# A change to a kernel

A Trainium2 kernel in raw Bass. Each change is traced through the code before it is run; then its result is given, and at the end why.

## The inputs

From the reference program:

~~~python
kernel_name = 'mk_gnn_preln_d1_gnn_r8_49c34e'
_drawn_inputs = setup_inputs
def setup_inputs(seed: int=0):
    np.random.seed(seed)
    _w = jnp.asarray
    def _rec_inputs():
        import jax
        import jax.numpy as jnp
        _gk = jax.random.key(seed)
        x = -0.000202 + 1 * jax.random.normal(jax.random.fold_in(_gk, 1), (12500, 128), jnp.float32)
        _s = jax.random.randint(jax.random.fold_in(_gk, 2), (200000,), 0, 12500, jnp.int32)
        _d = jax.random.randint(jax.random.fold_in(_gk, 3), (200000,), 0, 12500, jnp.int32)
        _loop = jnp.arange(12500, dtype=jnp.int32)
        src = jnp.concatenate([_s, _d, _loop])
        dst = jnp.concatenate([_d, _s, _loop])
        _o = jnp.argsort(dst, stable=True)
        src = src[_o]
        dst = dst[_o]
        edge_attr_64 = 0.000155561 + 1.00019 * jax.random.normal(jax.random.fold_in(_gk, 11), (412500, 64), jnp.float32)
        return (x, src, dst, edge_attr_64)
    x, src, dst, edge_attr_64 = _rec_inputs()
    def _L0_gnn_setup():
        import jax, jax.numpy as jnp
        import numpy as np
        N_NODES, N_EDGES = (6250, 75000)
        NODE_DIM, EDGE_DIM = (128, 64)
        H, HD = (4, 32)
        key = jax.random.key(seed)
        k = jax.random.split(key, 6)
        node_features = jax.random.normal(k[0], (N_NODES, NODE_DIM), jnp.float32)
        edge_indices = jax.random.randint(k[1], (2, N_EDGES), 0, N_NODES, jnp.int32)
        edge_features = jax.random.normal(k[2], (N_EDGES, EDGE_DIM), jnp.float32)
        W_node = jax.random.normal(k[3], (H * HD, NODE_DIM), jnp.float32) / np.sqrt(NODE_DIM).astype(np.float32)
        W_edge = jax.random.normal(k[4], (H * HD, EDGE_DIM), jnp.float32) / np.sqrt(EDGE_DIM).astype(np.float32)
        a = jax.random.normal(k[5], (H, 3 * HD), jnp.float32)
        return {'node_features': node_features, 'edge_indices': edge_indices, 'edge_features': edge_features, 'W_node': W_node, 'W_edge': W_edge, 'a': a}
    _L0_gnn_all = _L0_gnn_setup()
    _L0_gnn_in = {k: v for k, v in _L0_gnn_all.items() if k in ('W_node', 'W_edge', 'a')}
    del _L0_gnn_all
    return {'x': x, 'src': src, 'dst': dst, 'edge_attr_64': edge_attr_64, 'L0_gnn_W_node': _L0_gnn_in['W_node'], 'L0_gnn_W_edge': _L0_gnn_in['W_edge'], 'L0_gnn_a': _L0_gnn_in['a']}
def setup_inputs(seed=0):
    import zlib
    import numpy as np
    out = dict(_drawn_inputs(seed))
    spreads = {}
    factors = {}
    for name, (base, spread) in spreads.items():
        noise = np.random.default_rng([zlib.crc32(name.encode()), seed]).standard_normal(out[name].shape)
        drawn = base * np.exp(spread * noise) if base else spread * noise
        out[name] = jnp.asarray(drawn.astype(out[name].dtype))
    for name, factor in factors.items():
        out[name] = (out[name] * factor).astype(out[name].dtype)
    return out
~~~

## The kernel

This version passes the check below. Parts that the changes do not touch are left out, as marked.

~~~python
import concourse.bass as bass
from concourse import mybir
from contextlib import ExitStack
P = 128
N = 12500
E = 412500
D = 128
H = 4
HD = 32
K = 64
W = 98
NP = P * W
T = 3224
KB = 13
BLOCKS = T // KB
PAIRS2 = BLOCKS // 2
SLOTS = 4
HB = HD + 1
VAL = H * HB
ROW = VAL + H
COL = KB + 1
CL = 512
CE = P * T // CL
SENTINEL = 16000
BIG = 2.0 ** 126
EPS = 1e-5
NG = 7
STEPS = W // NG
UN = 8
ITERS = BLOCKS // UN
RING = 8
SINGLES = (2, 5, 8)
SINGLE_JOBS = {7: [(0, 0, 16, 12), (2, 104, 14, 10)], 0: [(0, 28, 30, 22)], 1: [(0, 80, 27, 21)], 2: [(1, 0, 25, 19)], 3: [(1, 44, 25, 19)], 4: [(1, 88, 23, 17)], 5: [(2, 0, 30, 22)], 6: [(2, 52, 30, 22)]}
PIECES = 8
PT = T // PIECES
def graph_attention_kernel(nc, x, x_t, src, dstf, dst16, lasts, ends, first, single, ea, w_node, w_node_t, a_blk, we2,
                           ident_c, centre_c, cols_c, out):
    fp32, bf16, i32, i16 = mybir.dt.float32, mybir.dt.bfloat16, mybir.dt.int32, mybir.dt.int16
    ALU = mybir.AluOpType
    ACT = mybir.ActivationFunctionType
    ds = bass.ds
    rows = nc.dram_tensor("rows_scratch", [NP, ROW], fp32).ap()
    tnode_d = nc.dram_tensor("tnode_scratch", [NP, H], fp32).ap()
    rest_d = nc.dram_tensor("rest_scratch", [NP, 1], fp32).ap()
    tdst_d = nc.dram_tensor("tdst_scratch", [P * T + NP, H], fp32).ap()
    state_d = nc.dram_tensor("state_scratch", [P * T + 1, ROW], fp32).ap()
    ctx = ExitStack()
    with ctx:
        def sb(name, shape, dt):
            return ctx.enter_context(nc.sbuf_tensor(name, shape, dt))
        def ps(name, cols):
            return ctx.enter_context(nc.psum_tensor(name, [P, cols], fp32))
        def sem(name):
            return ctx.enter_context(nc.semaphore(name))
        big = sb("big", [P, T * H], fp32)
        td = big[:, :].rearrange("p (t h) -> p t h", h=H)
        hT = big[:, 0:NP]
        xr = big[:, 0:NP].rearrange("p (w d) -> p w d", d=D)
        idx = sb("idx", [P, 2, SLOTS * KB], i32)
        sidx = sb("sidx", [1, len(SINGLES), P], i32)
        slots = sb("slots", [P, SLOTS * KB, ROW], fp32)
        V = sb("V", [P, 2, ROW * COL], fp32)
        R = sb("R", [P, 2, KB, ROW], fp32)
        eab = sb("eab", [P, 2, KB * P], fp32)
        pen = sb("pen", [P, BLOCKS, H, COL], bf16)
        pen_a = sb("pen_a", [P, T], bf16)
        att = sb("att", [P, H * COL], fp32)
        z = sb("z", [P, H * KB], fp32)
        z2 = sb("z2", [P, H * KB], fp32)
        dm = sb("dm", [P, H * KB], fp32)
        D1 = sb("D1", [P, 2, H * KB], fp32)
        D2 = sb("D2", [P, 2, H * COL], fp32)
        w_att = sb("w_att", [P, 2 * H], fp32)
        w_ext = sb("w_ext", [P, D + 2 * H], fp32)
        w_raw = sb("w_raw", [P, D], fp32)
        we_raw = sb("we_raw", [P, 2 * K], fp32)
        a_sb = sb("a_sb", [P, 3 * H], fp32)
        ident = sb("ident", [P, P], fp32)
        centre = sb("centre", [P, P], fp32)
        cols = sb("cols", [P, W + 4], fp32)
# ... lines 81 to 83 left out
        chunk_i = sb("chunk_i", [P, W + 1], i32)
        within = sb("within", [P, W + 1], fp32)
        cnt = sb("cnt", [P, W + 1], fp32)
        deg = sb("deg", [P, W], fp32)
        none_f = sb("none_f", [P, W], fp32)
        pick = sb("pick", [P, W], fp32)
        put_i = sb("put_i", [P, W], i32)
# ... lines 91 to 93 left out
        rstd = sb("rstd", [P, W], fp32)
        std = sb("std", [P, W], fp32)
        var_s = sb("var_s", [P, W], fp32)
# ... lines 97 to 121 left out
        A = ps("A", 2048)
        ps_ae = [ps("ae0", 512), ps("ae1", 512)]
        ps_w = ps("wexp", 512)
        ps_x = ps("extra", 512)
# ... lines 126 to 129 left out
        WE = D + 2 * H
# ... lines 131 to 135 left out
        half_done, w_done, w_copied, consts = sem("half_done"), sem("w_done"), sem("w_copied"), sem("consts")
        centre_done, squared, var_done, var_copied, std_done, projected, rows_ready = (
            sem("centre_done"), sem("squared"), sem("var_done"), sem("var_copied"), sem("std_done"),
            sem("projected"), sem("rows_ready"))
        rows_stored = [sem(f"rows_stored{k}") for k in range(2)]
        chunk_ready, chunk_dma, chunk_used = sem("chunk_ready"), [sem(f"chunk_dma{k}") for k in range(RING)], sem("chunk_used")
        put_ready, tnode_stored, scattered, rest_ready, rest_stored = (
            sem("put_ready"), sem("tnode_stored"), sem("scattered"), sem("rest_ready"), sem("rest_stored"))
# ... lines 144 to 147 left out
        ea_dma = [sem(f"ea_dma{k}") for k in range(2)]
        gather_dma = [sem(f"gather_dma{k}") for k in range(SLOTS)]
        sidx_dma = [sem(f"sidx_dma{k}") for k in range(len(SINGLES))]
        row_dma = {(k, m, e): sem(f"row_dma_{e}{k}_{m}") for k, jobs in SINGLE_JOBS.items() for m, _, _, _ in jobs
                   for e in ("sp", "act")}
        sidx_taken, single_turn = sem("sidx_taken"), sem("single_turn")
        store_dma = [sem(f"store_dma{k}") for k in range(2)]
        ae_done, logits_done, d_ready, w_ready, a_ready, val_done, scanned, copied = (
            sem("ae_done"), sem("logits_done"), sem("d_ready"), sem("w_ready"), sem("a_ready"), sem("val_done"),
            sem("scanned"), sem("copied"))
        end_packed, end_t, mf_done, fac_done, sf_done, end_back, fix_gather, fix_max, fix_exp, fix_ready, fix_dma = (
            sem("end_packed"), sem("end_t"), sem("mf_done"), sem("fac_done"), sem("sf_done"), sem("end_back"),
            sem("fix_gather"), sem("fix_max"), sem("fix_exp"), sem("fix_ready"), sem("fix_dma"))
        get_dma = [sem(f"get_dma{k}") for k in range(STEPS)]
        slots_taken = sem("slots_taken")
        em_done, group_done, stored = sem("em_done"), sem("group_done"), sem("stored")
        x_again = [sem(f"x_again{k}") for k in range(STEPS // 2)]
        block = ctx.enter_context(nc.Block())
        def after(eng, s, v):
            if not (isinstance(v, int) and v <= 0):
                eng.wait_ge(s, v)
        def by_single(i):
            return (i % UN in SINGLES or (i and i + UN in [a + i - i % UN for a in SINGLES])) and i > 0
        def pool_steps(i):
            return KB - 1 if by_single(i) else KB
        def gathered(it, q):
            s = q % SLOTS
            lap = sum(pool_steps(UN + b) for b in range(UN) if b % SLOTS == s)
            done = sum(pool_steps(b) for b in range(q + 1) if b % SLOTS == s)
            if isinstance(it, int) and it == 0:
                return 16 * done
            one = sum(pool_steps(UN + b) for b in range(q + 1) if b % SLOTS == s)
            zero = sum(pool_steps(b) for b in range(UN) if b % SLOTS == s)
            return it * (16 * lap) + 16 * (zero + one - lap)
        def single_rows(eng, m, p0, n, done):
            slot = SINGLES[m] % SLOTS
            for a in range(p0, p0 + n, 16):
                b = min(a + 16, p0 + n)
                _, at = nc.values_load_multi_w_load_instructions(
                    sidx[0:1, m, a:b], engines=(eng.engine,), min_val=0, max_val=NP - 1,
                    skip_runtime_bounds_check_because="node numbers of the input")
                for j in range(b - a):
                    eng.dma_start(slots[a + j:a + j + 1, slot * KB + KB - 1, :], rows[ds(at[j], 1), :]).then_inc(done, 16)
        def late(it, m, q):
            return isinstance(it, int) and (it + (1 if SINGLES[m] <= q else 0)) * UN + SINGLES[m] >= EB
        def single_lap(it, m, q):
            return it + (1 if SINGLES[m] <= q else 0)
        def loop(eng, body):
            for q in range(UN):
                body(0, q)
            with eng.Fori(1, ITERS - 1) as it:
                for q in range(UN):
                    body(it, q)
            for q in range(UN):
                body(ITERS - 1, q)
        EB = ITERS * UN
# ... lines 204 to 206 left out
        def tail_views():
            f = {}
            o = 0
            def take(n, parts=P):
                nonlocal o
                a = v_tail[0:parts, o:o + n]
                o += n
                return a
            f["pk"], f["pm"] = take(VAL), take(VAL)
            f["pw"], f["mk"] = take(P), take(P)
            f["mf"], f["e1"], f["e2"], f["sf"] = take(P + 1), take(P), take(P), take(P + 1)
            f["nm"] = take(P)
            assert o <= ROW * COL
            r0 = R[:, 0, :, :].rearrange("p a b -> p (a b)")
            q = 0
            def more(n, parts=P):
                nonlocal q
                a = r0[0:parts, q:q + n]
                q += n
                return a
            f["mf4"], f["g1"], f["g2"], f["sf4"] = more(P + 1, H), more(P, H), more(P, H), more(P + 1, H)
            f["cf"] = more(ROW)
            f["fx"] = more(3 * H)
            f["em"] = [more(NG * H).rearrange("p (w h) -> p w h", h=H) for _ in range(2)]
            f["tmp"] = more(VAL)
            f["den"] = more(H)
            f["dg"] = more(NG * H)
            assert q <= KB * ROW
            return f
        @block.sync
        def _(sp):
            sp.dma_start(last_b[:, :], lasts.broadcast_to([P, CL])).then_inc(loaded_lasts, 16)
            sp.dma_start(cols[:, :], cols_c).then_inc(loaded_lasts, 16)
            for a, b in ((w_raw, w_node), (we_raw, we2), (a_sb, a_blk), (centre, centre_c), (ident, ident_c)):
                sp.dma_start(a[:, :], b).then_inc(loaded_w, 16)
# ... lines 242 to 245 left out
            sp.dma_start(ends_s[:, :], ends).then_inc(loaded_ends, 16)
            sp.dma_start(first_i[:, :], first).then_inc(loaded_ends, 16)
            sp.wait_ge(zeroed, 1)
            sp.dma_start(state_d[P * T:P * T + 1, :], zero_row[:, :]).then_inc(zero_stored, 16)
            td_rows = tdst_d[0:P * T, :].rearrange("(p t) h -> p (t h)", p=P)
            sp.dma_start(idx[:, 0, :], src[:, 0:SLOTS * KB]).then_inc(idx_dma[0], 16)
            for m in range(len(SINGLES)):
                sp.dma_start(sidx[:, m, :], single[:, m * P:(m + 1) * P]).then_inc(sidx_dma[m], 16)
            sp.wait_ge(filled, 1)
            for k in range(H):
                sp.wait_ge(centre_done, 8 + k)
                sp.dma_start(td_rows[:, k * T:(k + 1) * T], fill).then_inc(tdst_filled, 16)
            for g in range(STEPS):
                sp.wait_ge(rows_ready, g + 1)
                sp.dma_start(rows.rearrange("(p w) r -> p w r", p=P)[:, g * NG:(g + 1) * NG, :], row_t[g % 2]).then_inc(rows_stored[g % 2], 16)
                if g == 6:
                    sp.wait_ge(tdst_filled, 64)
                    for d in range(2):
                        sp.dma_start(eab[:, d, :], ea[d * P:(d + 1) * P, :]).then_inc(ea_dma[d], 16)
            sp.dma_start(tnode_d.rearrange("(p w) h -> p (w h)", p=P), tnode[:, :, :].rearrange("p w h -> p (w h)")).then_inc(tnode_stored, 16)
            sp.wait_ge(rest_ready, 1)
            sp.dma_start(rest_d.rearrange("(p w) a -> p (w a)", p=P), rest[:, :]).then_inc(rest_stored, 16)
            sp.wait_ge(scattered, 16 * W)
            for k in range(PIECES):
                a, b = k * PT * H, (k + 1) * PT * H
                sp.dma_start(big[:, a:b], td_rows[:, a:b]).then_inc(td_dma[k], 16)
            for k in range(2):
                sp.wait_ge(rows_stored[k], 16 * (STEPS // 2))
            for m in range(len(SINGLES)):
                sp.wait_ge(sidx_dma[m], 16)
            sp.sem_inc(single_turn, 1)
            for q in range(UN):
                for m, p0, n, _ in SINGLE_JOBS.get(q, ()):
# ... lines 279 to 281 left out
            def store(b, k):
                sp.wait_ge(copied, b + 1)
                sp.dma_start(state_rows[:, ds(b * (KB * ROW), KB * ROW)], R[:, k, :, :].rearrange("p t r -> p (t r)")).then_inc(store_dma[k], 16)
            def body(it, q):
                i = it * UN + q
# ... lines 287 to 293 left out
                if q % 2 == 0:
                    d = it * (UN // 2) + q // 2
                    sp.wait_ge(ae_done, d + 1)
                    sp.dma_start(eab[:, q // 2 % 2, :], ea[ds(d * P + 2 * P, P), :]).then_inc(ea_dma[q // 2 % 2], 16)
                if not (isinstance(i, int) and i == 0):
                    store(i - 1, 1 - q % 2)
                for m, p0, n, _ in SINGLE_JOBS.get(q, ()):
                    if not late(it, m, q):
                        lap = single_lap(it, m, q)
                        sp.wait_ge(sidx_dma[m], lap * 16 + 16)
                        after(sp, val_done, lap * UN + SINGLES[m] - SLOTS + 1)
                        sp.sem_inc(single_turn, 1)
                        single_rows(sp, m, p0, n, row_dma[q, m, "sp"])
                for m, a in enumerate(SINGLES):
                    if q == a % UN:
                        lap = it + 1 if a < UN else it
                        if not (isinstance(it, int) and (lap * UN + a >= EB or lap == 0)):
                            after(sp, sidx_taken, lap * len(SINGLES) - len(SINGLES) + m + 1)
                            sp.dma_start(sidx[:, m, :], single[:, ds(lap * (len(SINGLES) * P) + m * P, P)]).then_inc(sidx_dma[m], 16)
            loop(sp, body)
            store(EB - 1, 1)
            sp.wait_ge(d_ready, EB)
            for m in range(STEPS // 2):
                a, b = m * 2 * NG, (m + 1) * 2 * NG
                sp.dma_start(xr[:, a:b, :], x.rearrange("(p w) d -> p w d", p=P)[:, a:b, :]).then_inc(x_again[m], 16)
            o = out[0:NP, :].rearrange("(p w) d -> p w d", p=P)
            for g in range(STEPS):
                sp.wait_ge(group_done, g + 1)
                sp.dma_start(o[:, g * NG:(g + 1) * NG, :], xr[:, g * NG:(g + 1) * NG, :]).then_inc(stored, 16)
            sp.wait_ge(stored, 16 * STEPS)
            sp.wait_ge(fix_dma, 16)
        @block.gpsimd
        def _(pool):
            def gather(buf, table, index, done):
                pool.indirect_dma_start(buf, None, table, bass.IndirectOffsetOnAxis(ap=index, axis=0)).then_inc(done, 16)
            def scatter(table, index, buf, done):
                pool.indirect_dma_start(table, bass.IndirectOffsetOnAxis(ap=index, axis=0), buf, None).then_inc(done, 16)
            nc.gpsimd.memset(minus_half[:, :], -0.5)
            pool.drain()
            pool.wait_ge(loaded_lasts, 32)
            nc.gpsimd.tensor_tensor(half_n[:, :], cols[:, 0:W + 1], minus_half[:, 0:1].broadcast_to([P, W + 1]), ALU.add).then_inc(half_done, 1)
            for k in range(W + 1):
                if k % 9 == 0:
                    pool.wait_ge(chunk_ready, k // 9 + 1)
                if k >= RING:
                    pool.wait_ge(chunk_used, k - RING + 1)
                gather(ring[:, k % RING, :], dst16[:, :], chunk_i[:, k:k + 1], chunk_dma[k % RING])
            pool.wait_ge(tdst_filled, 64)
            pool.wait_ge(put_ready, 1)
            for g in range(STEPS):
                pool.wait_ge(rows_ready, g + 1)
                for n in range(NG):
                    k = g * NG + n
                    scatter(tdst_d[:, :], put_i[:, k:k + 1], tnode[:, k, :], scattered)
            pool.wait_ge(loaded_ends, 32)
            pool.wait_ge(tnode_stored, 16)
            gather(t_first[:, :], tnode_d[:, :], first_i[:, 0:1], first_dma)
            for k in range(2):
                pool.wait_ge(rows_stored[k], 16 * (STEPS // 2))
            def body(it, q):
                s = q % SLOTS
                if s == 0:
                    pool.wait_ge(idx_dma[q // SLOTS], it * 16 + 16)
                after(pool, val_done, it * UN + q - SLOTS + 1)
                pool.sem_inc(slots_taken, 1)
                i = it * UN + q
                for j in range(pool_steps(i if isinstance(i, int) else UN + q)):
                    gather(slots[:, s * KB + j, :], rows[:, :], idx[:, q // SLOTS, s * KB + j:s * KB + j + 1], gather_dma[s])
# ... lines 362 to 377 left out
            pool.wait_ge(fix_ready, 1)
            pool.wait_ge(stored, 16 * STEPS)
            scatter(out[:, :], fix_i[:, 0:1], x_first[:, :], fix_dma)
        @block.scalar
        def _(act):
            act.wait_ge(half_done, 1)
            act.wait_ge(loaded_lasts, 32)
            def count_chunks(m):
                for k in range(9 * m, 9 * m + 9):
                    nc.scalar.activation(junk_a[k % 9], last_b[:, :], ACT.Sign, bias=half_n[:, k:k + 1], scale=-1.0, accum_out=sgn[:, k:k + 1])
                act.drain()
                nc.scalar.activation(chunk_i[:, 9 * m:9 * m + 9], sgn[:, 9 * m:9 * m + 9], ACT.Copy, bias=CL / 2.0, scale=0.5).then_inc(chunk_ready, 1)
            def copy_weights():
                act.wait_ge(w_done, 1)
                act.wait_ge(consts, 1)
                nc.scalar.copy(w_ext[:, D:D + 2 * H], ps_x[:, 128:128 + 2 * H])
                nc.scalar.copy(w_att[0:K, 0:H], ps_x[0:K, 256:256 + H])
                nc.scalar.copy(w_att[K:2 * K, H:2 * H], ps_x[K:2 * K, 256:256 + H]).then_inc(w_copied, 1)
            def node_step(g):
                act.wait_ge(centre_done, g + 1)
                after(act, var_done, g - 1)
                nc.scalar.activation(sq[g % 2], centred[g % 2], ACT.Square)
                nc.scalar.activation(hT[:, g * NG * P:(g + 1) * NG * P], centred[g % 2], ACT.Relu).then_inc(squared, 1)
            def deviation(part):
                a, b = part * W // 2, (part + 1) * W // 2
                act.wait_ge(var_copied, part + 1)
                nc.scalar.activation(std[:, a:b], var_s[:, a:b], ACT.Sqrt).then_inc(std_done, 1)
            count_chunks(0)
            copy_weights()
# ... lines 407 to 438 left out
            def copy_state(b, k, it, q):
                if isinstance(b, int):
                    after(act, store_dma[k], 16 * (b // 2))
                else:
                    after(act, store_dma[k], it * (8 * UN) + 16 * ((q - 1) // 2))
                nc.scalar.copy(R[:, k, :, :], vcols(k)[:, :, 1:COL].rearrange("p c t -> p t c")).then_inc(copied, 1)
# ... lines 445 to 464 left out
            for g in range(STEPS):
                act.wait_ge(get_dma[g], 16 * NG)
                after(act, group_done, g - 1)
                k = g * NG % 49
                nc.scalar.activation(f["em"][g % 2], slots[:, k:k + NG, VAL:ROW], ACT.Exp, scale=-1.0).then_inc(em_done, 1)
        @block.vector
        def _(dve):
# ... lines 472 to 474 left out
            nc.vector.memset(w_att[:, :], 0.0)
            nc.vector.memset(D2[:, :, :], -BIG)
            nc.vector.memset(att[:, :], 0.0)
            for k in range(2):
                nc.vector.memset(row_t[k], 1.0)
            dve.drain().then_inc(filled, 1)
            dve.sem_inc(zeroed, 1)
            dve.sem_inc(consts, 1)
            def count_within(k):
                dve.wait_ge(chunk_dma[k % RING], 16 * (k // RING + 1))
                nc.vector.tensor_scalar(junk_v[k % RING], ring[:, k % RING, :], cols[:, k:k + 1], None, ALU.is_lt, ALU.add,
                                        accum_out=within[:, k:k + 1]).then_inc(chunk_used, 1)
            def variance(part):
                a, b = part * W // 2, (part + 1) * W // 2
                dve.wait_ge(var_done, 7 * (part + 1))
                nc.vector.tensor_scalar(var_s[:, a:b], var_p[part], 1.0 / D, EPS, ALU.mult, ALU.add).then_inc(var_copied, 1)
            def project_copy(g):
                dve.wait_ge(projected, g + 1)
                after(dve, rows_stored[g % 2], 16 * (g // 2))
                for a, b, bank in proj:
                    v = bank[:, 0:(b - a) * WE].rearrange("p (w r) -> p w r", r=WE)
                    r = rstd[:, g * NG + a:g * NG + b]
                    nc.vector.tensor_tensor(
                        row_t[g % 2][:, a:b, 0:VAL].rearrange("p w (h v) -> p w h v", h=H)[:, :, :, 0:HD],
                        v[:, :, 0:D].rearrange("p w (h v) -> p w h v", h=H),
                        r.rearrange("p (w a b) -> p w a b", a=1, b=1).broadcast_to([P, b - a, H, HD]), ALU.mult)
                    rb = r.rearrange("p (w a) -> p w a", a=1).broadcast_to([P, b - a, H])
                    nc.vector.tensor_tensor(row_t[g % 2][:, a:b, VAL:ROW], v[:, :, D:D + H], rb, ALU.mult)
                    last = nc.vector.tensor_tensor(tnode[:, g * NG + a:g * NG + b, :], v[:, :, D + H:WE], rb, ALU.mult)
                last.then_inc(rows_ready, 1)
            dve.wait_ge(loaded_lasts, 32)
            for k in range(W + 1):
                if k % RING == 0:
                    dve.drain()
                count_within(k)
                if k == 60:
                    dve.wait_ge(loaded_dst, 16)
                    nc.vector.tensor_tensor(pen_a[:, 1:T], dst_s[:, 1:T], dst_s[:, 0:T - 1], ALU.is_equal)
                    nc.vector.memset(pen_a[:, 0:1], 0.0)
                    dve.drain()
                    nc.vector.tensor_scalar(pen_a[:, :], pen_a[:, :], 2.0 * BIG, -BIG, ALU.mult, ALU.add).then_inc(pen_a_done, 1)
                if k == 80:
                    variance(0)
                if k == 93:
                    variance(1)
            dve.drain()
            nc.vector.tensor_copy(cnt[:, :], chunk_i[:, :])
            dve.drain()
            nc.vector.scalar_tensor_tensor(cnt[:, :], cnt[:, :], float(CE), within[:, :], ALU.mult, ALU.add)
            dve.drain()
            nc.vector.tensor_tensor(deg[:, :], cnt[:, 1:W + 1], cnt[:, 0:W], ALU.subtract)
            nc.vector.scalar_tensor_tensor(pick[:, :], cols[:, 0:W], float(P * T), cnt[:, 0:W], ALU.add, ALU.subtract)
            dve.drain()
            nc.vector.tensor_scalar(none_f[:, :], deg[:, :], 0.0, None, ALU.is_equal)
            nc.vector.tensor_scalar(rest[:, :], deg[:, :], -1.0, float(E), ALU.mult, ALU.add).then_inc(rest_ready, 1)
            dve.drain()
            nc.vector.tensor_tensor(pick[:, :], pick[:, :], none_f[:, :], ALU.mult)
            dve.drain()
            nc.vector.tensor_tensor(put_i[:, :], pick[:, :], cnt[:, 0:W], ALU.add).then_inc(put_ready, 1)
            dve.drain()
            nc.vector.tensor_scalar(pick[:, :], cnt[:, 1:W + 1], -1.0, float(P * T + 1), ALU.mult, ALU.add)
            dve.drain()
            nc.vector.tensor_tensor(pick[:, :], pick[:, :], none_f[:, :], ALU.mult)
            dve.drain()
            nc.vector.scalar_tensor_tensor(get_i[:, :], cnt[:, 1:W + 1], -1.0, pick[:, :], ALU.add, ALU.add)
            dve.wait_ge(std_done, 2)
            nc.vector.reciprocal(rstd[:, :], std[:, :])
            dve.drain()
            nc.vector.tensor_tensor(std[:, :], rstd[:, :], rstd[:, :], ALU.mult)
            dve.drain()
            nc.vector.tensor_tensor(std[:, :], std[:, :], var_s[:, :], ALU.mult)
            dve.drain()
            nc.vector.tensor_scalar(std[:, :], std[:, :], -0.5, 1.5, ALU.mult, ALU.add)
            dve.drain()
            nc.vector.tensor_tensor(rstd[:, :], rstd[:, :], std[:, :], ALU.mult)
            dve.drain()
            for g in range(STEPS):
                project_copy(g)
            nc.vector.memset(pen[:, :, :, 0:1], -BIG).then_inc(pen_set, 1)
            dve.wait_ge(loaded_ends, 32)
            nc.vector.tensor_scalar(junk_w, dst_s, ends_s[:, 1:2], None, ALU.is_equal, ALU.add, accum_out=flag[:, 4:5])
            nc.vector.tensor_tensor(flag[:, 0:1], ends_s[:, 0:1], ends_s[:, 1:2], ALU.is_equal)
            nc.vector.tensor_tensor(flag[:, 1:2], ends_s[:, 1:2], ends_s[:, 2:3], ALU.is_equal)
            nc.vector.tensor_tensor(flag[:, 2:3], ends_s[:, 2:3], ends_s[:, 3:4], ALU.is_equal)
# ... lines 559 to 569 left out
            dve.drain()
            nc.vector.tensor_tensor(fix_i[:, :], flag[:, 7:8], cols[:, W + 2:W + 3], ALU.add).then_inc(flags_done, 1)
            def targets(k):
                dve.wait_ge(td_dma[k], 16)
                a, b = k * PT, (k + 1) * PT
                if k == 0:
                    dve.wait_ge(first_dma, 16)
                    nc.vector.tensor_copy(td[:, 0, :], t_first[:, :])
                    dve.drain()
                for h in range(H):
                    nc.vector.tensor_tensor_scan(td[:, a:b, h], pen_a[:, a:b], td[:, a:b, h],
                                                 td[:, a - 1, h:h + 1] if k else -BIG, ALU.min, ALU.max)
            def logits(it, q):
                i = it * UN + q
                v = q % 2
                s = q % SLOTS
                dve.wait_ge(gather_dma[s], gathered(it, q))
                if by_single(i if isinstance(i, int) else UN + q):
                    for k, jobs in SINGLE_JOBS.items():
                        for m, _, n_sp, n_act in jobs:
                            if SINGLES[m] % UN == q:
                                lap = it if SINGLES[m] < UN else it - 1
                                dve.wait_ge(row_dma[k, m, "sp"], lap * (16 * n_sp) + 16 * n_sp)
                                dve.wait_ge(row_dma[k, m, "act"], lap * (16 * n_act) + 16 * n_act)
                nc.vector.tensor_tensor(hk(z[:, :]), slots[:, s * KB:(s + 1) * KB, VAL:ROW].rearrange("p t h -> p h t"),
                                        td[:, ds(i * KB, KB), :].rearrange("p t h -> p h t"), ALU.add)
                dve.drain()
                if v == 0:
                    dve.wait_ge(ae_done, it * (UN // 2) + q // 2 + 1)
                nc.vector.tensor_tensor(hk(z2[:, :]), hk(z[:, :]),
                                        ps_ae[q // 2 % 2][:, v * H * KB:(v + 1) * H * KB].rearrange("p (t h) -> p h t", h=H),
                                        ALU.add).then_inc(logits_done, 1)
                dve.drain()
                nc.vector.scalar_tensor_tensor(hk(att[:, :])[:, :, 1:COL], hk(z2[:, :]), 0.2, hk(z2[:, :]), ALU.mult, ALU.max)
                dve.drain()
                after(dve, copied, i - 1)
                nc.vector.tensor_tensor_scan(mcols(v), pen[:, ds(i, 1), :, :].rearrange("p a h t -> p (a h t)"), att[:, :], 0.0, ALU.min, ALU.max)
                dve.drain()
# ... lines 608 to 612 left out
                nc.vector.scalar_tensor_tensor(hk(D2[:, v, :])[:, :, 1:COL], pen[:, ds(i, 1), :, 1:COL].rearrange("p a h t -> p (a h) t"),
                                               -BIG, hk(dm[:, :]), ALU.add, ALU.add)
                dve.drain().then_inc(d_ready, 1)
            def sums(b, k, s, fresh):
                dve.wait_ge(w_ready, b + 1)
# ... lines 618 to 632 left out
            def body(it, q):
                first_block = isinstance(it, int) and it == 0 and q == 0
                logits(it, q)
                if isinstance(it, int) and it == 0 and q < PIECES - 1:
                    targets(q + 1)
                if not first_block:
                    sums(it * UN + q - 1, 1 - q % 2, (q - 1) % SLOTS, isinstance(it, int) and it == 0 and q == 1)
# ... lines 640 to 733 left out
        def _(pe):
# ... lines 735 to 739 left out
            def centring(g):
                pe.wait_ge(loaded_x[g], 16)
                after(pe, squared, g - 1)
                for a, b in ((0, 512), (512, NG * P)):
                    last = mm(centred[g % 2][:, a:b], centre[:, :], hT[:, g * NG * P + a:g * NG * P + b], start=True, stop=True)
                last.then_inc(centre_done, 1)
            centring(0)
            pe.wait_ge(w_copied, 1)
            for g in range(STEPS):
# ... lines 749 to 751 left out
                for n in range(NG):
                    last = mm(var_p[g // 7][:, g % 7 * NG + n:g % 7 * NG + n + 1], sq[g % 2][:, n * P:(n + 1) * P], ones[:, :], start=True, stop=True)
                last.then_inc(var_done, 1)
            pe.wait_ge(var_copied, 2)
            for g in range(STEPS):
                after(pe, rows_ready, g)
                for a, b, bank in proj:
                    for n in range(a, b):
                        last = mm(bank[:, (n - a) * WE:(n - a + 1) * WE], hT[:, (g * NG + n) * P:(g * NG + n + 1) * P], w_ext[:, :],
                                  start=True, stop=True)
                last.then_inc(projected, 1)
            pe.wait_ge(rows_ready, STEPS)
            def body(it, q):
                if q % 2 == 0:
                    k = q // 2 % 2
                    pe.wait_ge(ea_dma[k], it * 32 + 16 * (q // 4 + 1))
                    after(pe, logits_done, it * UN + q - 2)
                    for n in range(KB):
                        last = mm(ps_ae[k][:, n * 2 * H:(n + 1) * 2 * H], eab[:, k, n * P:(n + 1) * P], w_att[:, :], start=True, stop=True)
                    last.then_inc(ae_done, 1)
            loop(pe, body)
            f = tail_views()
            pe.wait_ge(end_packed, 1)
            tp(ps_ae[0][:, 0:P], f["pk"][:, 0:D], ident[:, :])
            tp(ps_ae[0][:, P:2 * P], f["pm"][:, 0:D], ident[:, :])
            mm(ps_ae[0][:, 2 * P:3 * P], f["pw"], ident[:, :], start=True, stop=True)
            tp(ps_ae[1][0:H, 0:P], f["pk"][:, D:VAL], ident[:, :])
            tp(ps_ae[1][0:H, P:2 * P], f["pm"][:, D:VAL], ident[:, :]).then_inc(end_t, 1)
            pe.wait_ge(sf_done, 1)
            tp(ps_x[:, 0:D], f["sf"][:, 0:P], ident[:, :])
            tp(ps_x[:, D:VAL], f["sf4"][:, 0:P], ident[0:H, 0:H])
            tp(ps_x[:, VAL:ROW], f["mf4"][:, 0:P], ident[0:H, 0:H]).then_inc(end_back, 1)
def kernel(**inputs):
    import numpy as _np
# ... lines 786 to 811 left out
    single = _np.zeros((ITERS + 1, len(SINGLES), P), _np.int32)
    for it in range(ITERS):
        for m, a in enumerate(SINGLES):
            if it * UN + a < BLOCKS:
                single[it, m] = last_step[:, it * UN + a]
    single = single.reshape(1, -1)
    eap = _np.zeros((P * T, K), f4)
    eap[:E] = ea
    eat = eap.reshape(P, PAIRS2, KB, 2, K).transpose(1, 3, 4, 2, 0).reshape(PAIRS2 * P, KB * P)
    eat = _np.concatenate([eat, _np.zeros((2 * P, KB * P), f4)])
    a_blk = _np.zeros((P, 3 * H), f4)
    for h in range(H):
        for k in range(3):
            a_blk[h * HD:(h + 1) * HD, k * H + h] = att[h, k * HD:(k + 1) * HD]
    cols = _np.zeros((P, W + 4), f4)
# ... lines 827 to 837 left out
    for name, a in given.items():
        a = _np.ascontiguousarray(a)
        arrays[f"in_{name}_dram"] = a
        args.append(nc.dram_tensor(f"in_{name}_dram", a.shape, _mybir.dt.from_np(a.dtype), kind="ExternalInput").ap())
    args.append(nc.dram_tensor("out_0_dram", (NP + P, D), _mybir.dt.float32, kind="ExternalOutput").ap())
# ... lines 843 to 846 left out
~~~

## The check

Each version is built for the chip and then run in the instruction-level simulator with its race detector on. The run must end, and the outputs must be finite and agree with the reference within bounds. A version can fail by a data race, a semaphore race, a deadlock, NaN or inf, wrong values, a read of memory that it has not written, or a refusal by the build. The simulator fills memory that was never written with NaN and refuses most reads of bytes that still belong to an earlier tile. The race detector takes semaphore waits and drains, with what follows from them, as order. Queue order serves between TensorE's matmuls and transposes, except in the row-tile case below; on another engine it does not order a compute instruction's write after an earlier compute instruction's read, whatever the distance. It also counts as data races, when nothing orders them, two engines on one PSUM bank and 32-partition quadrant, reads included; two matmuls from different row tiles of one tiling mode into one bank and quadrant; and two Pool instructions in which different Q7 cores both read or both write the same 16 partitions, the cores being counted from each operand's start partition. A wait on an engine's compute instruction covers its earlier compute instructions. Most reads of SBUF or PSUM bytes last written under another tensor's name are refused, padding included.

## Change 1, to the kernel above

~~~diff
--- before.py
+++ after.py
@@ -33,6 +33,8 @@
 SINGLE_JOBS = {7: [(0, 0, 16, 12), (2, 104, 14, 10)], 0: [(0, 28, 30, 22)], 1: [(0, 80, 27, 21)], 2: [(1, 0, 25, 19)], 3: [(1, 44, 25, 19)], 4: [(1, 88, 23, 17)], 5: [(2, 0, 30, 22)], 6: [(2, 52, 30, 22)]}
 PIECES = 8
 PT = T // PIECES
+Q = 32
+GW = P + Q
 def graph_attention_kernel(nc, x, x_t, src, dstf, dst16, lasts, ends, first, single, ea, w_node, w_node_t, a_blk, we2,
                            ident_c, centre_c, cols_c, out):
     fp32, bf16, i32, i16 = mybir.dt.float32, mybir.dt.bfloat16, mybir.dt.int32, mybir.dt.int16
@@ -43,6 +45,7 @@
     tnode_d = nc.dram_tensor("tnode_scratch", [NP, H], fp32).ap()
     rest_d = nc.dram_tensor("rest_scratch", [NP, 1], fp32).ap()
     tdst_d = nc.dram_tensor("tdst_scratch", [P * T + NP, H], fp32).ap()
+    at_d = nc.dram_tensor("at_scratch", [1, (ITERS + 1) * len(SINGLES) * P], i32).ap()
     state_d = nc.dram_tensor("state_scratch", [P * T + 1, ROW], fp32).ap()
     ctx = ExitStack()
     with ctx:
@@ -57,6 +60,8 @@
         hT = big[:, 0:NP]
         xr = big[:, 0:NP].rearrange("p (w d) -> p w d", d=D)
         idx = sb("idx", [P, 2, SLOTS * KB], i32)
+        s_node = sb("s_node", [P, (ITERS + 1) * len(SINGLES)], i32)
+        s_byte = sb("s_byte", [P, (ITERS + 1) * len(SINGLES)], i32)
         sidx = sb("sidx", [1, len(SINGLES), P], i32)
         slots = sb("slots", [P, SLOTS * KB, ROW], fp32)
         V = sb("V", [P, 2, ROW * COL], fp32)
@@ -70,7 +75,8 @@
         dm = sb("dm", [P, H * KB], fp32)
         D1 = sb("D1", [P, 2, H * KB], fp32)
         D2 = sb("D2", [P, 2, H * COL], fp32)
-        w_att = sb("w_att", [P, 2 * H], fp32)
+        w_att = sb("w_att", [P, 4 * GW], fp32)
+        ae_t = sb("ae_t", [P, KB * Q], fp32)
         w_ext = sb("w_ext", [P, D + 2 * H], fp32)
         w_raw = sb("w_raw", [P, D], fp32)
         we_raw = sb("we_raw", [P, 2 * K], fp32)
@@ -151,9 +157,10 @@
         row_dma = {(k, m, e): sem(f"row_dma_{e}{k}_{m}") for k, jobs in SINGLE_JOBS.items() for m, _, _, _ in jobs
                    for e in ("sp", "act")}
         sidx_taken, single_turn = sem("sidx_taken"), sem("single_turn")
+        nodes_loaded, bytes_ready, bytes_stored = sem("nodes_loaded"), sem("bytes_ready"), sem("bytes_stored")
         store_dma = [sem(f"store_dma{k}") for k in range(2)]
-        ae_done, logits_done, d_ready, w_ready, a_ready, val_done, scanned, copied = (
-            sem("ae_done"), sem("logits_done"), sem("d_ready"), sem("w_ready"), sem("a_ready"), sem("val_done"),
+        ae_done, ae_taken, d_ready, w_ready, a_ready, val_done, scanned, copied = (
+            sem("ae_done"), sem("ae_taken"), sem("d_ready"), sem("w_ready"), sem("a_ready"), sem("val_done"),
             sem("scanned"), sem("copied"))
         end_packed, end_t, mf_done, fac_done, sf_done, end_back, fix_gather, fix_max, fix_exp, fix_ready, fix_dma = (
             sem("end_packed"), sem("end_t"), sem("mf_done"), sem("fac_done"), sem("sf_done"), sem("end_back"),
@@ -179,15 +186,16 @@
             one = sum(pool_steps(UN + b) for b in range(q + 1) if b % SLOTS == s)
             zero = sum(pool_steps(b) for b in range(UN) if b % SLOTS == s)
             return it * (16 * lap) + 16 * (zero + one - lap)
+        row_bytes = rows.rearrange("n r -> (n r)").bitcast(mybir.dt.uint8)
         def single_rows(eng, m, p0, n, done):
             slot = SINGLES[m] % SLOTS
             for a in range(p0, p0 + n, 16):
                 b = min(a + 16, p0 + n)
                 _, at = nc.values_load_multi_w_load_instructions(
-                    sidx[0:1, m, a:b], engines=(eng.engine,), min_val=0, max_val=NP - 1,
-                    skip_runtime_bounds_check_because="node numbers of the input")
+                    sidx[0:1, m, a:b], engines=(eng.engine,), min_val=0, max_val=(NP - 1) * 4 * ROW,
+                    skip_runtime_bounds_check_because="row offsets of node numbers of the input")
                 for j in range(b - a):
-                    eng.dma_start(slots[a + j:a + j + 1, slot * KB + KB - 1, :], rows[ds(at[j], 1), :]).then_inc(done, 16)
+                    eng.dma_start(slots[a + j:a + j + 1, slot * KB + KB - 1, :].bitcast(mybir.dt.uint8), row_bytes[ds(at[j], 4 * ROW)]).then_inc(done, 16)
         def late(it, m, q):
             return isinstance(it, int) and (it + (1 if SINGLES[m] <= q else 0)) * UN + SINGLES[m] >= EB
         def single_lap(it, m, q):
@@ -249,8 +257,7 @@
             sp.dma_start(state_d[P * T:P * T + 1, :], zero_row[:, :]).then_inc(zero_stored, 16)
             td_rows = tdst_d[0:P * T, :].rearrange("(p t) h -> p (t h)", p=P)
             sp.dma_start(idx[:, 0, :], src[:, 0:SLOTS * KB]).then_inc(idx_dma[0], 16)
-            for m in range(len(SINGLES)):
-                sp.dma_start(sidx[:, m, :], single[:, m * P:(m + 1) * P]).then_inc(sidx_dma[m], 16)
+            sp.dma_start(s_node[:, :], single.rearrange("a (p k) -> (a p) k", p=P)).then_inc(nodes_loaded, 16)
             sp.wait_ge(filled, 1)
             for k in range(H):
                 sp.wait_ge(centre_done, 8 + k)
@@ -262,6 +269,8 @@
                     sp.wait_ge(tdst_filled, 64)
                     for d in range(2):
                         sp.dma_start(eab[:, d, :], ea[d * P:(d + 1) * P, :]).then_inc(ea_dma[d], 16)
+            sp.wait_ge(bytes_ready, 1)
+            sp.dma_start(at_d.rearrange("a (p k) -> (a p) k", p=P), s_byte[:, :]).then_inc(bytes_stored, 16)
             sp.dma_start(tnode_d.rearrange("(p w) h -> p (w h)", p=P), tnode[:, :, :].rearrange("p w h -> p (w h)")).then_inc(tnode_stored, 16)
             sp.wait_ge(rest_ready, 1)
             sp.dma_start(rest_d.rearrange("(p w) a -> p (w a)", p=P), rest[:, :]).then_inc(rest_stored, 16)
@@ -269,6 +278,9 @@
             for k in range(PIECES):
                 a, b = k * PT * H, (k + 1) * PT * H
                 sp.dma_start(big[:, a:b], td_rows[:, a:b]).then_inc(td_dma[k], 16)
+            sp.wait_ge(bytes_stored, 16)
+            for m in range(len(SINGLES)):
+                sp.dma_start(sidx[:, m, :], at_d[:, m * P:(m + 1) * P]).then_inc(sidx_dma[m], 16)
             for k in range(2):
                 sp.wait_ge(rows_stored[k], 16 * (STEPS // 2))
             for m in range(len(SINGLES)):
@@ -309,7 +321,7 @@
                         lap = it + 1 if a < UN else it
                         if not (isinstance(it, int) and (lap * UN + a >= EB or lap == 0)):
                             after(sp, sidx_taken, lap * len(SINGLES) - len(SINGLES) + m + 1)
-                            sp.dma_start(sidx[:, m, :], single[:, ds(lap * (len(SINGLES) * P) + m * P, P)]).then_inc(sidx_dma[m], 16)
+                            sp.dma_start(sidx[:, m, :], at_d[:, ds(lap * (len(SINGLES) * P) + m * P, P)]).then_inc(sidx_dma[m], 16)
             loop(sp, body)
             store(EB - 1, 1)
             sp.wait_ge(d_ready, EB)
@@ -339,8 +351,8 @@
                     pool.wait_ge(chunk_used, k - RING + 1)
                 gather(ring[:, k % RING, :], dst16[:, :], chunk_i[:, k:k + 1], chunk_dma[k % RING])
             pool.wait_ge(tdst_filled, 64)
-            pool.wait_ge(put_ready, 1)
-            for g in range(STEPS):
+            for g in range(STEPS):
+                pool.wait_ge(put_ready, 1 if g < STEPS - 1 else 2)
                 pool.wait_ge(rows_ready, g + 1)
                 for n in range(NG):
                     k = g * NG + n
@@ -391,8 +403,10 @@
                 act.wait_ge(w_done, 1)
                 act.wait_ge(consts, 1)
                 nc.scalar.copy(w_ext[:, D:D + 2 * H], ps_x[:, 128:128 + 2 * H])
-                nc.scalar.copy(w_att[0:K, 0:H], ps_x[0:K, 256:256 + H])
-                nc.scalar.copy(w_att[K:2 * K, H:2 * H], ps_x[K:2 * K, 256:256 + H]).then_inc(w_copied, 1)
+                for j in range(2):
+                    last = nc.scalar.copy(w_att[j * K:(j + 1) * K, :].rearrange("p (a c) -> p a c", c=GW)[:, :, j * H:(j + 1) * H],
+                                          ps_x[j * K:(j + 1) * K, 256:256 + H].rearrange("p (a c) -> p a c", a=1).broadcast_to([K, 4, H]))
+                last.then_inc(w_copied, 1)
             def node_step(g):
                 act.wait_ge(centre_done, g + 1)
                 after(act, var_done, g - 1)
@@ -502,6 +516,32 @@
                     nc.vector.tensor_tensor(row_t[g % 2][:, a:b, VAL:ROW], v[:, :, D:D + H], rb, ALU.mult)
                     last = nc.vector.tensor_tensor(tnode[:, g * NG + a:g * NG + b, :], v[:, :, D + H:WE], rb, ALU.mult)
                 last.then_inc(rows_ready, 1)
+            def positions(a, b, c):
+                nc.vector.tensor_copy(cnt[:, c:b + 1], chunk_i[:, c:b + 1])
+                dve.drain()
+                nc.vector.scalar_tensor_tensor(cnt[:, c:b + 1], cnt[:, c:b + 1], float(CE), within[:, c:b + 1], ALU.mult, ALU.add)
+                dve.drain()
+                nc.vector.tensor_tensor(deg[:, a:b], cnt[:, a + 1:b + 1], cnt[:, a:b], ALU.subtract)
+                nc.vector.scalar_tensor_tensor(pick[:, a:b], cols[:, a:b], float(P * T), cnt[:, a:b], ALU.add, ALU.subtract)
+                dve.drain()
+                nc.vector.tensor_scalar(none_f[:, a:b], deg[:, a:b], 0.0, None, ALU.is_equal)
+                dve.drain()
+                nc.vector.tensor_tensor(pick[:, a:b], pick[:, a:b], none_f[:, a:b], ALU.mult)
+                dve.drain()
+                nc.vector.tensor_tensor(put_i[:, a:b], pick[:, a:b], cnt[:, a:b], ALU.add).then_inc(put_ready, 1)
+            def inverse_deviation():
+                dve.wait_ge(std_done, 2)
+                nc.vector.reciprocal(rstd[:, :], std[:, :])
+                dve.drain()
+                nc.vector.tensor_tensor(std[:, :], rstd[:, :], rstd[:, :], ALU.mult)
+                dve.drain()
+                nc.vector.tensor_tensor(std[:, :], std[:, :], var_s[:, :], ALU.mult)
+                dve.drain()
+                nc.vector.tensor_scalar(std[:, :], std[:, :], -0.5, 1.5, ALU.mult, ALU.add)
+                dve.drain()
+                nc.vector.tensor_tensor(rstd[:, :], rstd[:, :], std[:, :], ALU.mult)
+                dve.drain()
+            EARLY = W - NG
             dve.wait_ge(loaded_lasts, 32)
             for k in range(W + 1):
                 if k % RING == 0:
@@ -513,43 +553,30 @@
                     nc.vector.memset(pen_a[:, 0:1], 0.0)
                     dve.drain()
                     nc.vector.tensor_scalar(pen_a[:, :], pen_a[:, :], 2.0 * BIG, -BIG, ALU.mult, ALU.add).then_inc(pen_a_done, 1)
-                if k == 80:
+                if k == 40:
+                    dve.wait_ge(nodes_loaded, 16)
+                    nc.vector.tensor_scalar(s_byte[:, :], s_node[:, :], float(4 * ROW), None, ALU.mult).then_inc(bytes_ready, 1)
+                if k == 72:
                     variance(0)
-                if k == 93:
+                if k == 86:
                     variance(1)
-            dve.drain()
-            nc.vector.tensor_copy(cnt[:, :], chunk_i[:, :])
-            dve.drain()
-            nc.vector.scalar_tensor_tensor(cnt[:, :], cnt[:, :], float(CE), within[:, :], ALU.mult, ALU.add)
-            dve.drain()
-            nc.vector.tensor_tensor(deg[:, :], cnt[:, 1:W + 1], cnt[:, 0:W], ALU.subtract)
-            nc.vector.scalar_tensor_tensor(pick[:, :], cols[:, 0:W], float(P * T), cnt[:, 0:W], ALU.add, ALU.subtract)
-            dve.drain()
-            nc.vector.tensor_scalar(none_f[:, :], deg[:, :], 0.0, None, ALU.is_equal)
+                if k == EARLY + 1:
+                    dve.drain()
+                    positions(0, EARLY, 0)
+                if k == EARLY + 4:
+                    inverse_deviation()
+                if k == EARLY + 6:
+                    project_copy(0)
+            dve.drain()
+            positions(EARLY, W, EARLY + 1)
             nc.vector.tensor_scalar(rest[:, :], deg[:, :], -1.0, float(E), ALU.mult, ALU.add).then_inc(rest_ready, 1)
+            for g in range(1, STEPS):
+                project_copy(g)
+            nc.vector.tensor_scalar(pick[:, :], cnt[:, 1:W + 1], -1.0, float(P * T + 1), ALU.mult, ALU.add)
             dve.drain()
             nc.vector.tensor_tensor(pick[:, :], pick[:, :], none_f[:, :], ALU.mult)
             dve.drain()
-            nc.vector.tensor_tensor(put_i[:, :], pick[:, :], cnt[:, 0:W], ALU.add).then_inc(put_ready, 1)
-            dve.drain()
-            nc.vector.tensor_scalar(pick[:, :], cnt[:, 1:W + 1], -1.0, float(P * T + 1), ALU.mult, ALU.add)
-            dve.drain()
-            nc.vector.tensor_tensor(pick[:, :], pick[:, :], none_f[:, :], ALU.mult)
-            dve.drain()
             nc.vector.scalar_tensor_tensor(get_i[:, :], cnt[:, 1:W + 1], -1.0, pick[:, :], ALU.add, ALU.add)
-            dve.wait_ge(std_done, 2)
-            nc.vector.reciprocal(rstd[:, :], std[:, :])
-            dve.drain()
-            nc.vector.tensor_tensor(std[:, :], rstd[:, :], rstd[:, :], ALU.mult)
-            dve.drain()
-            nc.vector.tensor_tensor(std[:, :], std[:, :], var_s[:, :], ALU.mult)
-            dve.drain()
-            nc.vector.tensor_scalar(std[:, :], std[:, :], -0.5, 1.5, ALU.mult, ALU.add)
-            dve.drain()
-            nc.vector.tensor_tensor(rstd[:, :], rstd[:, :], std[:, :], ALU.mult)
-            dve.drain()
-            for g in range(STEPS):
-                project_copy(g)
             nc.vector.memset(pen[:, :, :, 0:1], -BIG).then_inc(pen_set, 1)
             dve.wait_ge(loaded_ends, 32)
             nc.vector.tensor_scalar(junk_w, dst_s, ends_s[:, 1:2], None, ALU.is_equal, ALU.add, accum_out=flag[:, 4:5])
@@ -583,6 +610,9 @@
                 i = it * UN + q
                 v = q % 2
                 s = q % SLOTS
+                if v == 0:
+                    dve.wait_ge(ae_done, it * (UN // 2) + q // 2 + 1)
+                    nc.vector.transpose(ae_t[:, :], ps_ae[q // 2 % 2][:, 0:KB * Q]).then_inc(ae_taken, 1)
                 dve.wait_ge(gather_dma[s], gathered(it, q))
                 if by_single(i if isinstance(i, int) else UN + q):
                     for k, jobs in SINGLE_JOBS.items():
@@ -594,11 +624,8 @@
                 nc.vector.tensor_tensor(hk(z[:, :]), slots[:, s * KB:(s + 1) * KB, VAL:ROW].rearrange("p t h -> p h t"),
                                         td[:, ds(i * KB, KB), :].rearrange("p t h -> p h t"), ALU.add)
                 dve.drain()
-                if v == 0:
-                    dve.wait_ge(ae_done, it * (UN // 2) + q // 2 + 1)
                 nc.vector.tensor_tensor(hk(z2[:, :]), hk(z[:, :]),
-                                        ps_ae[q // 2 % 2][:, v * H * KB:(v + 1) * H * KB].rearrange("p (t h) -> p h t", h=H),
-                                        ALU.add).then_inc(logits_done, 1)
+                                        ae_t[:, :].rearrange("p (t c) -> p c t", c=Q)[:, v * H:(v + 1) * H, :], ALU.add)
                 dve.drain()
                 nc.vector.scalar_tensor_tensor(hk(att[:, :])[:, :, 1:COL], hk(z2[:, :]), 0.2, hk(z2[:, :]), ALU.mult, ALU.max)
                 dve.drain()
@@ -765,9 +792,10 @@
                 if q % 2 == 0:
                     k = q // 2 % 2
                     pe.wait_ge(ea_dma[k], it * 32 + 16 * (q // 4 + 1))
-                    after(pe, logits_done, it * UN + q - 2)
-                    for n in range(KB):
-                        last = mm(ps_ae[k][:, n * 2 * H:(n + 1) * 2 * H], eab[:, k, n * P:(n + 1) * P], w_att[:, :], start=True, stop=True)
+                    after(pe, ae_taken, it * (UN // 2) + q // 2 - 1)
+                    for a in range(4):
+                        last = mm(ps_ae[k][:, 0:KB * Q], w_att[:, a * P:(a + 1) * P], eab[:, k, a * KB * Q:(a + 1) * KB * Q],
+                                  start=a == 0, stop=a == 3)
                     last.then_inc(ae_done, 1)
             loop(pe, body)
             f = tail_views()
@@ -817,7 +845,7 @@
     single = single.reshape(1, -1)
     eap = _np.zeros((P * T, K), f4)
     eap[:E] = ea
-    eat = eap.reshape(P, PAIRS2, KB, 2, K).transpose(1, 3, 4, 2, 0).reshape(PAIRS2 * P, KB * P)
+    eat = eap.reshape(4, Q, PAIRS2, 2, KB, K).transpose(2, 3, 5, 0, 4, 1).reshape(PAIRS2 * P, KB * P)
     eat = _np.concatenate([eat, _np.zeros((2 * P, KB * P), f4)])
     a_blk = _np.zeros((P, 3 * H), f4)
     for h in range(H):
~~~

### Trace

1. Hunks in order.
 - Constants `Q = 32`, `GW = 160`.
 - DRAM `at_d` [1, 12288] (`ITERS` = 31, so 32·3·128).
 - SBUF `s_node` and `s_byte` [128, 96], `w_att` widened to 640 columns, `ae_t` [128, 416].
 - Semaphores: three new ones; `ae_taken` replaces `logits_done`.
 - `single_rows`: byte offsets into a uint8 view of `rows`.
 - Sync: loads `s_node`, stores `s_byte` to `at_d`, loads `sidx` from `at_d`.
 - Pool: `put_ready` threshold 1, then 2 for the last group.
 - ScalarE: `w_att` written in four places.
 - VectorE: `positions`, `inverse_deviation` and `project_copy(0)` inside the count loop; `get_i` after the projections.
 - `logits`: a VectorE transpose into `ae_t`.
 - TensorE: four accumulating matmuls.
 - Host: new layout of `eat`.

2. Matmul operands. `w_att[:, a*P:(a+1)*P]` is [128, 128], `eab[:, k, a*416:(a+1)*416]` is [128, 416], and the output is 416 fp32 columns, 1664 of a bank's 2048 bytes. The four slices end at 1664 = `KB * P`. Nonzero weight columns are 160a + c with c in 0..7. In slice a, column 160a + c becomes output partition 32a + c: a=1 gives 160−128 = 32, and a=3 gives 480−384 = 96. Column 320 lies only in 256..383. Each slice therefore contributes to its own eight rows and zeros elsewhere. `start=a == 0` clears the bits once, and the other three add. The full 128 output rows are written.

3. Who writes all of `w_att`? `nc.vector.memset(w_att[:, :], 0.0)` precedes the drain and `dve.sem_inc(consts, 1)`, and ScalarE waits on `consts`. Each copy is [64, 4, 4] in and out: `a=1` broadcast to 4, against stride 160. j=0 covers partitions 0..63 and columns 0..3 of each group; j=1 covers 64..127 and columns 4..7. `last.then_inc(w_copied, 1)` covers both. TensorE waits on `w_copied`.

4. Host layout. p = 32a + q, and the step is 26·pair + 13·j + t. `transpose(2, 3, 5, 0, 4, 1)` gives rows 64j + feature and columns 416a + 32t + q. Then ps_ae[32a + c, 32t + q] holds channel c = 4j + h for edge partition 32a + q. The old layout interleaved j as step parity; its read `v*H*KB` with 4 columns per step recovered step 13v + t. The new form must index j = v instead, and it does.

5. Transpose. The Trainium skill's VectorE page says the transpose yields independently transposed 32×32 blocks. Shape 128 × 416 is 4 × 13 such blocks. Entry (32a + c, 32t + q) moves to (32a + q, 32t + c). The read `"p (t c) -> p c t"` sliced `[v*H:(v+1)*H]` is [128, 4, 13] and matches. Is a PSUM source legal? The PSUM page lets VectorE read PSUM in any dtype, and this is the instruction's only tensor input. The DMA page lists this path as SBUF to SBUF, so some doubt about the builder remains.

6. `ae_t` order. After the transpose comes the `z` add, then `dve.drain()`, then the `z2` read, so the write is complete. For q=1 no new transpose occurs, and the same tile is read with v=1. At q=2 the transpose overwrites it; drains after the q=1 `z2` read separate them.

7. Bank handshake. For pair d, TensorE waits `ae_taken >= d - 1`. At d=0 and 1 no wait is issued. At d=2, value 1 means transpose 0 of bank 0 is done. At it=15, q=4, d=62 needs 61, so transposes 0..60 are done, including d−2. At d=123 the wait is 122. VectorE waits `ae_done >= d + 1`. Neither needs a later event of the other. Refill of `eab` still follows `ae_done`.

8. Byte offsets. `ROW` = 136, so a row has 544 bytes. The largest is 12543·544 = 6,823,392, below 2^24, hence exact in the fp32 ALU. The view has 12544·544 bytes, and the largest offset plus 544 ends exactly there. Source is [544] against destination [1, 544] in uint8: equal bytes, but the ranks differ; the printed lines do not show whether the builder accepts that.

9. The `at_d` chain. `s_node` load increments `nodes_loaded`; VectorE waits 16 at k=40, multiplies, increments `bytes_ready`; sync waits, stores, waits `bytes_stored` 16, then loads `sidx`. Both rearranges use the same (p k) split, so the flat order is preserved. Later refills reach lap 30: 30·384 + 2·128 + 128 = 11904, inside 12288. `sidx_dma` still gets its first 16 before the first wait.

10. Early positions. At k=92 `positions(0, 91, 0)` reads `chunk_i` 0..91 and `within` 0..91. Column 91 belongs to ScalarE group 10; Pool waited on `chunk_ready` 11 before gathering 90, and VectorE waited on that gather's semaphore. The added drain finishes `within`. `deg` 0..90 needs `cnt` 0..91, present. The second call fills `cnt` 92..98 and uses the earlier `cnt` 91. Pool groups 0..12 use `put_i` 0..90 after value 1; group 13 uses 91..97 after value 2. The concurrent write of 91..97 touches other bytes.

11. Is `pick` overwritten while the last `put_i` instruction may still read it? The drain after that instruction was removed, and `project_copy` prints none. Yet `project_copy(13)` waits `projected` 14, TensorE's step 13 waits `rows_ready` 13, and that increment comes from a VectorE instruction after `put_i`. A wait on it covers the earlier read, so the overwrite is ordered through TensorE.

12. Could the earlier waits hang? `variance(0)` moves from 80 to 72, both in ScalarE chunk group 8; `variance(1)` moves from 93 to 86, from group 10 to 9, so `var_copied` comes no later in terms of ScalarE groups. `inverse_deviation` at k=95 needs `std_done` 2, hence `var_copied` 2, already given at 86. `project_copy(0)` at 97 needs `projected` 1, whose waits (`var_copied` 2, `rows_ready` 0) are met. ScalarE's interleaving is left out; the comparison with the old thresholds shows no new cycle in the printed lines. Pool blocks only on chunks VectorE has yet to count, and ScalarE's printed counting does not wait on Pool.

13. Do the early `project_copy(0)` writes meet live data? It writes `row_t[0]`, holding its persistent ones column, and `tnode`. The remaining count uses `ring`, `junk_v`, `cols` and `within`. Declarations of `row_t` and `tnode` are left out. `rstd` is drained in `inverse_deviation`. `get_i` now follows, but its users come only in the tail, after VectorE's block signals.

14. Space grows by 384 + 384 + 2528 + 1664 = 4960 bytes per partition. The visible tensors, old sizes, come to about 167,500 of about 212,992 bytes; the total cannot be formed because declarations are left out.

15. Weighing: no certain fault is met. The remaining doubts are the builder's treatment of the PSUM-sourced transpose and of the byte-view DMA with different ranks. The riskiest new access is the `pick` overwrite without a drain, closed by `after(pe, rows_ready, g)` followed by `dve.wait_ge(projected, g + 1)`. The forecast is a pass.

Verdict before the run: it passes the check (chance of passing: 79 in 100).

### Result

The version passed the check. It also gave the right result on a Trainium2 chip.

## Why change 1 passed

A near version deadlocked:

~~~text
DeadlockException: Deadlock detected!
simulate(): machine quiescent with 18 timeline(s) still parked — deadlock:
  Core 0: DVE waits for SP, SP waits for DVE.
  The program has branches, so an instruction said to be still to come may never run.
  Core 0: DVE is stuck at I-6256 (TensorScalarPtr, kernel.py:496): nodes_loaded (Sem194) is 0 and must be >= 16. SP I-8
~~~

From that version to this one:

~~~diff
--- before.py
+++ after.py
@@ -259,6 +259,4 @@
             sp.dma_start(idx[:, 0, :], src[:, 0:SLOTS * KB]).then_inc(idx_dma[0], 16)
             sp.dma_start(s_node[:, :], single.rearrange("a (p k) -> (a p) k", p=P)).then_inc(nodes_loaded, 16)
-            sp.wait_ge(bytes_ready, 1)
-            sp.dma_start(at_d.rearrange("a (p k) -> (a p) k", p=P), s_byte[:, :]).then_inc(bytes_stored, 16)
             sp.wait_ge(filled, 1)
             for k in range(H):
@@ -272,4 +270,6 @@
                     for d in range(2):
                         sp.dma_start(eab[:, d, :], ea[d * P:(d + 1) * P, :]).then_inc(ea_dma[d], 16)
+            sp.wait_ge(bytes_ready, 1)
+            sp.dma_start(at_d.rearrange("a (p k) -> (a p) k", p=P), s_byte[:, :]).then_inc(bytes_stored, 16)
             sp.dma_start(tnode_d.rearrange("(p w) h -> p (w h)", p=P), tnode[:, :, :].rearrange("p w h -> p (w h)")).then_inc(tnode_stored, 16)
             sp.wait_ge(rest_ready, 1)
@@ -493,6 +493,4 @@
                 nc.vector.memset(row_t[k], 1.0)
             dve.drain().then_inc(filled, 1)
-            dve.wait_ge(nodes_loaded, 16)
-            nc.vector.tensor_scalar(s_byte[:, :], s_node[:, :], float(4 * ROW), None, ALU.mult).then_inc(bytes_ready, 1)
             dve.sem_inc(zeroed, 1)
             dve.sem_inc(consts, 1)
@@ -556,4 +554,7 @@
                     dve.drain()
                     nc.vector.tensor_scalar(pen_a[:, :], pen_a[:, :], 2.0 * BIG, -BIG, ALU.mult, ALU.add).then_inc(pen_a_done, 1)
+                if k == 40:
+                    dve.wait_ge(nodes_loaded, 16)
+                    nc.vector.tensor_scalar(s_byte[:, :], s_node[:, :], float(4 * ROW), None, ALU.mult).then_inc(bytes_ready, 1)
                 if k == 72:
                     variance(0)
~~~

The riskiest place is the new VectorE wait on a sync DMA, because sync itself first waits on VectorE. In program order sync runs `sp.wait_ge(zeroed, 1)`, stores the zero row, loads `idx`, and only then issues the `s_node` load that increments `nodes_loaded`. VectorE raises the former with `dve.sem_inc(zeroed, 1)`.

The near version put `dve.wait_ge(nodes_loaded, 16)` in front of that increment, so each engine held back what the other awaited. The message agrees: DVE is stuck at a TensorScalarPtr with `nodes_loaded` at 0, needing 16, and DVE and SP wait for each other. The text for SP is cut off, so `zeroed` as its wait is likely, read from the printed order.

Here the wait and the multiply stand under `if k == 40:`, after `zeroed` and `consts` are raised. Sync can pass, load `s_node` and reach its group loop. Its own `sp.wait_ge(bytes_ready, 1)` follows that loop. The loop needs `rows_ready` 14, which VectorE reaches after k=40 without needing `at_d` or `sidx`. The cycle is open. The rule comes from the code: a wait must not precede, on its own engine, an increment that its producer needs first.

The trace in hindsight. Reasons only partly cover the risk. Step 9 follows `nodes_loaded`, `bytes_ready` and `bytes_stored`, but never mentions `zeroed`, the increment on which the near version hung; step 12 checks other moved waits.

Step 9, "Later refills reach lap 30: 30·384 + 2·128 + 128 = 11904", is false: the guard `lap * UN + a >= EB` bars m=2 there (240 + 8 = 248). The furthest refill is m=1, ending at 11776.

Step 12, "Pool blocks only on chunks VectorE has yet to count", is false: it also waits on `chunk_ready` from ScalarE. The same step's "ScalarE's printed counting does not wait on Pool" is false too: `act.wait_ge(half_done, 1)` comes before the counting, and Pool raises `half_done`; Pool does so before its gathers, so no cycle follows.

The result settles the doubts of steps 5 and 8, the PSUM transpose and the byte-view DMA; both ran correctly, on the chip too. Steps 12, 13 and 14 rested partly on left-out lines.

To carry over. When a change adds a wait for a DMA, list what the issuing engine must wait for before it issues that DMA, and check that each of those semaphores that the waiting engine itself raises is raised before the new wait.
